# A change to a kernel

A Trainium2 kernel in raw Bass. Each change is traced through the code before it is run; then its result is given, and at the end why.

## The inputs

The reference program's inputs, by name, type and shape:

~~~text
L0_attn_x: float32 [8, 512, 128]
L0_attn_Wq: float32 [128, 1024]
L0_attn_Wk: float32 [128, 1024]
L0_attn_Wv: float32 [128, 1024]
L0_attn_Wo: float32 [1024, 128]
L0_attn_rel_emb: float32 [32, 16]
L0_ffn_gate_w: float32 [2, 128]
L0_ffn_w1: float32 [2, 128, 512]
L0_ffn_b1: float32 [2, 512]
L0_ffn_w2: float32 [2, 512, 128]
L0_ffn_b2: float32 [2, 128]
L0_ffn_sw1: float32 [128, 512]
L0_ffn_sb1: float32 [512]
L0_ffn_sw2: float32 [512, 128]
L0_ffn_sb2: float32 [128]
L0_c: float32 [8, 128]
L0_wmod: float32 [128, 768]
~~~

## The kernel

This version passes the check below. Parts that the changes do not touch are left out, as marked.

~~~python
from contextlib import ExitStack
import numpy as np
import concourse.bass as bass
from concourse import mybir
F32 = mybir.dt.float32
F16 = mybir.dt.float16
BF16 = mybir.dt.bfloat16
ALU = mybir.AluOpType
ACT = mybir.ActivationFunctionType
AXX = mybir.AxisListType.X
P = 128
B, S, D = 8, 512, 128
H, DK = 16, 64
TPB = S // P
TILES = B * TPB
PAIRS = H // 2
ITERS = B * PAIRS
RING = 3
UNROLL = 6
LOOPS = (ITERS - 4) // UNROLL
HID, EXPERTS = 512, 3
HC = HID // P
CHUNKS = EXPERTS * HC
EPS = 1e-5
# ... lines 25 to 29 left out
M_SCALE = 32.0
# ... lines 31 to 65 left out
def adaln_program(nc, ins, consts, out):
    x_d = ins["L0_attn_x"].rearrange("b s d -> (b s) d").rearrange("(t p) d -> p t d", p=P)
    out_d = out.rearrange("b s d -> (b s) d").rearrange("(t p) d -> p t d", p=P)
    bias_scratch = nc.dram_tensor("bias_scratch", (P, H, OFFS), F32, kind="Internal").ap()
    ctx = ExitStack()
    with ctx:
        ctx.enter_context(nc.allow_non_contiguous_dma(reason="small transposed vectors"))
        def sb(name, shape, dt=F32):
            return ctx.enter_context(nc.sbuf_tensor(name, shape, dt))
        def sem(name):
            return ctx.enter_context(nc.semaphore(name))
        bank = [ctx.enter_context(nc.psum_tensor(f"bank{i}", [P, 512], F32)) for i in range(8)]
        x = sb("x", [P, TILES * D])
        hT_hi = sb("hT_hi", [P, B * S], F16)
        hT_lo = sb("hT_lo", [P, B * S], F16)
# ... lines 81 to 83 left out
        attn_T = w_raw[:, 0:B * S]
        k_lo = sb("k_lo", [P, H * S], F16)
        exp_bias = sb("exp_bias", [P, H * BAND])
        pair_hi = sb("pair_hi", [P, 2 * S], F16)
        pair_lo = sb("pair_lo", [P, 2 * S], F16)
        q_hilo = sb("q_hilo", [P, RING * 2 * S], F16)
# ... lines 90 to 94 left out
        probs = sb("probs", [P, 2 * TPB * S])
# ... lines 96 to 100 left out
        ctxT = sb("ctxT", [P, S])
        ctxT_lo = sb("ctxT_lo", [P, S], F16)
        attn_part = sb("attn_part", [P, S])
        ident = sb("ident_sb", [P, P])
# ... lines 105 to 117 left out
        wmod = sb("wmod", [P, 6 * D])
        mod = sb("mod", [P, 6 * B])
        gates = sb("gates", [P, 2 * 4 * B])
        b1T = sb("b1T", [P, CHUNKS])
        b2T = sb("b2T", [P, EXPERTS + 2])
        b2g = sb("b2g", [P, B])
# ... lines 124 to 126 left out
        gate_lo = sb("gate_lo", [P, 2 * P], F16)
        stats = sb("stats", [P, TILES * 6])
        mean_var = sb("mean_var", [P, TILES * 2])
# ... lines 130 to 142 stand in the diff
         stored) = map(sem, ("consts_in", "x_in", "small_in", "attn_w_in", "ffn_w_in", "wmod_in", "bias_out",
                             "bias_in", "far_in", "spread_a", "spread_b", "stored"))
        mrow_in = [sem("mrow_in0"), sem("mrow_in1")]
        setup_dve = sem("setup_dve")
        setup_act = sem("setup_act")
        setup_pe = sem("setup_pe")
        w_hi_done, w_lo_done = sem("w_hi_done"), sem("w_lo_done")
        fills = sem("fills")
        far_rows = sem("far_rows")
        ln = [{k: sem(f"ln{ph}_{k}") for k in ("stats", "aggr", "eps", "rstd", "xn", "xT", "h32", "hi", "lo")}
              for ph in range(2)]
        (proj_done, scores_done, tops_done, top_done, topT_done, mrow_done, qkv_hi, qkv_lo, exp_done, band_done,
         lo_dve, lo_pool, pv_done, recip_done, norm_done, ctxT_done, ctx_out, ctx_lo, wo_done, wout_read,
# ... lines 156 to 162 stand in the diff
        block = ctx.enter_context(nc.Block())
        def st_bank(kt):
            return bank[kt % 2]
        def s_bank(t):
            return bank[2 + t % 2]
        PV, PROJ, TURN, WOUT = bank[4], bank[5], bank[6], bank[7]
        def slot(ring, hh):
            return (2 * ring + hh) * S
        def attention(eng, iteration):
            iteration(0, 0)
            iteration(1, 1)
            with eng.Fori(0, LOOPS) as j:
                for u in range(UNROLL):
# ... lines 176 to 181 stand in the diff
            (WQ, 1024, ins["L0_attn_Wq"]), (WK, 1024, ins["L0_attn_Wk"]), (WV, 1024, ins["L0_attn_Wv"]),
            (WO, 1024, ins["L0_attn_Wo"].rearrange("(g p) n -> p g n", p=P)),
            (W1, 1024, ins["L0_ffn_w1"].rearrange("e d h -> d e h")),
# ... lines 185 to 197 left out
        def w_view(o, n, src):
            t = w_raw[:, o:o + n]
            return t if len(src.shape) == 2 else t.rearrange("p (g n) -> p g n", n=src.shape[-1])
        @block.sync
        def _(sp):
            sp.dma_start(x[:, :].rearrange("p (t d) -> p t d", d=D), x_d).then_inc(x_in, 16)
            for o, n, src in w_pieces[:ATTN_PIECES]:
                sp.dma_start(w_view(o, n, src), src).then_inc(attn_w_in, 16)
            for o, n, src in w_pieces[ATTN_PIECES:]:
                sp.dma_start(w_view(o, n, src), src).then_inc(ffn_w_in, 16)
            sp.wait_ge(setup_act, 3)
            sp.dma_start(bias_scratch.rearrange("p h m -> h p m"),
                         eb_row[:, :].unsqueeze(1).to_broadcast([H, P, OFFS])).then_inc(bias_out, 16)
            sp.wait_ge(bias_out, 16)
            toeplitz = bass.AP(tensor=bias_scratch.tensor, offset=bias_scratch.offset + P - 1,
                               ap=[[H * OFFS - 1, P], [OFFS, H], [1, BAND]])
            sp.dma_start(exp_bias[:, :].rearrange("p (h c) -> p h c", h=H), toeplitz).then_inc(bias_in, 16)
            def max_row_in(n, ring, hh):
                sp.wait_ge(mrow_done, 2 * n + hh + 1)
# ... lines 217 to 219 left out
            def spread(dst, src, done):
                sp.dma_start(dst.rearrange("p (h c) -> p h c", h=2), src).then_inc(done, 16)
            def spread_q(n, ring):
                o = slot(ring, 0)
                sp.wait_ge(qkv_hi, 3 * n + 1)
                spread(q_hilo[0:DK, o:o + 2 * S], pair_hi[:, 0:S], spread_a)
                spread(q_ext[0:DK, o:o + 2 * S], pair_hi[:, 0:S], spread_b)
                sp.wait_ge(qkv_lo, 3 * n + 1)
                spread(q_hilo[DK:P, o:o + 2 * S], pair_lo[:, 0:S], spread_a)
            def spread_k(n, ring):
                o = slot(ring, 0)
                sp.wait_ge(qkv_hi, 3 * n + 2)
                spread(k_hihi[0:DK, o:o + 2 * S], pair_hi[:, S:2 * S], spread_a)
                spread(k_hihi[DK:P, o:o + 2 * S], pair_hi[:, S:2 * S], spread_a)
                sp.wait_ge(qkv_lo, 3 * n + 2)
                at = (((n + PAIRS) << 1) & (2 * PAIRS - 2)) << 9
                spread(k_lo[0:DK, bass.ds(at, 2 * S)], pair_lo[:, S:2 * S], spread_b)
            def iteration(it, i):
                max_row_in(it, i % RING, 1)
                if not is_at(it, ITERS - 2) and not is_at(it, ITERS - 1):
                    spread_q(it + 2, (i + 2) % RING)
                    spread_k(it + 2, (i + 2) % RING)
                if not is_at(it, ITERS - 1):
                    max_row_in(it + 1, (i + 1) % RING, 0)
            sp.wait_ge(far_in, 16 * 2 * RING)
            spread_q(0, 0)
            spread_k(0, 0)
            max_row_in(0, 0, 0)
# ... lines 248 to 260 stand in the diff
            pool.dma_start(cT[:, 0:B], ins["L0_c"].rearrange("b d -> d b")).then_inc(small_in, 16)
            pool.dma_start(rel[:, :], ins["L0_attn_rel_emb"]).then_inc(small_in, 16)
            pool.dma_start(relT[:, :], ins["L0_attn_rel_emb"].rearrange("n h -> h n")).then_inc(small_in, 16)
            pool.dma_start(rel_all[:, :].rearrange("p (n h) -> p n h", h=H),
                           bass.AP(tensor=ins["L0_attn_rel_emb"].tensor, offset=ins["L0_attn_rel_emb"].offset,
                                   ap=[[0, P], [H, BUCKETS], [1, H]])).then_inc(small_in, 16)
            pool.dma_start(wmod[:, :], ins["L0_wmod"]).then_inc(wmod_in, 16)
            pool.dma_start(b1T[:, 0:2 * HC].rearrange("p (e c) -> p e c", e=2),
                           ins["L0_ffn_b1"].rearrange("e (c p) -> p e c", p=P)).then_inc(small_in, 16)
            pool.dma_start(b1T[:, 2 * HC:3 * HC],
                           ins["L0_ffn_sb1"].rearrange("(c p) -> p c", p=P)).then_inc(small_in, 16)
            pool.dma_start(b2T[:, 0:2], ins["L0_ffn_b2"].rearrange("e p -> p e")).then_inc(small_in, 16)
            pool.dma_start(b2T[:, 2:3], ins["L0_ffn_sb2"].rearrange("(p o) -> p o", o=1)).then_inc(small_in, 16)
            pool.dma_start(gateT[:, :], ins["L0_ffn_gate_w"].rearrange("e p -> p e")).then_inc(small_in, 16)
# ... lines 275 to 292 stand in the diff
            def numerators(n, hh):
                g2 = ((n & (PAIRS - 1)) * 2 + hh) * BAND
                for kt in range(TPB):
                    q0, q1, c0 = band_of(kt)
                    o = (hh * TPB + kt) * S
                    pool.wait_ge(exp_done, 8 * n + 4 * hh + kt + 1)
                    at = ((g2 << kt) >> kt) + c0
                    pool.tensor_tensor(probs[:, o + q0:o + q1], probs[:, o + q0:o + q1],
                                       exp_bias[:, bass.ds(at, q1 - q0)], ALU.mult).then_inc(band_done, 1)
                    if kt in POOL_LO:
                        pool.wait_ge(band_done, 8 * n + 4 * hh + kt + 1)
                        pool.tensor_tensor(probs_lo[:, o:o + S], probs[:, o:o + S],
                                           probs[:, o:o + S].bitcast(BF16)[:, 1:2 * S:2],
                                           ALU.subtract).then_inc(lo_pool, 1)
            def context_lo(n):
                pool.wait_ge(ctx_out, n + 1)
                pool.tensor_tensor(ctxT_lo[:, :], ctxT[:, :], ctxT[:, :].bitcast(BF16)[:, 1:2 * S:2],
                                   ALU.subtract).then_inc(ctx_lo, 1)
            def add_pairs(m):
                y = attn_T[:, bass.ds(((m >> 2) & (B - 1)) * S, S)]
                pool.wait_ge(wout_read, m + 2)
                pool.wait_ge(summed, m + 1)
                pool.tensor_tensor(y, y, attn_part[:, :], ALU.add).then_inc(summed, 1)
            def iteration(it, i):
                if not is_at(it, 0) and not is_at(it, 1):
                    context_lo(it - 2)
                numerators(it, 0)
                numerators(it, 1)
                if i % 2 == 1 and not is_at(it, 1):
# ... lines 322 to 330 stand in the diff
            act.dma_start(onehot[:, :], consts["onehot"]).then_inc(consts_in, 16)
            act.dma_start(select[:, :], consts["select"]).then_inc(consts_in, 16)
            act.dma_start(rowmask[:, :], consts["rowmask"]).then_inc(consts_in, 16)
# ... lines 334 to 336 left out
            act.activation(cT[:, B:2 * B], cT[:, 0:B], ACT.Exp, scale=-1.0).then_inc(setup_act, 1)
            act.wait_ge(setup_pe, 1)
            act.activation(mod[:, :], PROJ[:, 0:6 * B], ACT.Copy).then_inc(setup_act, 1)
# ... lines 340 to 363 stand in the diff
            act.wait_ge(setup_dve, 12)
            act.activation(k_lo[DK:P, :].rearrange("p (a c) -> p a c", c=P),
                           far_tile[DK:P, :].unsqueeze(2).to_broadcast([DK, H * TPB, P]),
                           ACT.Copy).then_inc(far_rows, 1)
            def exponentials(n, hh, kts):
                for kt in kts:
                    if kt == 0 and not (isinstance(n, int) and n == 0):
                        act.wait_ge(pv_done, 2 * n - 1 + hh)
                    o = (hh * TPB + kt) * S
                    act.wait_ge(scores_done, 8 * n + 4 * hh + kt + 1)
                    act.activation(probs[:, o:o + S], st_bank(kt)[:, :], ACT.Exp).then_inc(exp_done, 1)
            def pair_hi_part(n, k):
# ... lines 376 to 379 left out
                act.activation(pair_hi[:, k * S:k * S + S], PROJ[:, :], ACT.Copy).then_inc(qkv_hi, 1)
            def v_hi_part(n, ring):
                act.wait_ge(proj_done, 3 * n + 3)
                o = ring * 2 * TPB * VP
                act.activation(v_hi[:, o:o + 2 * TPB * VP].rearrange("p (a c) -> p a c", c=VP)[:, :, 0:DK],
                               PROJ[:, :].rearrange("p (a c) -> p a c", c=DK), ACT.Copy).then_inc(qkv_hi, 1)
            def max_row_out(n, hh):
# ... lines 387 to 389 left out
                act.activation(max_row[:, hh * P:hh * P + P], TURN[0:TPB, 0:P], ACT.Copy,
                               scale=-1.0 / M_SCALE).then_inc(mrow_done, 1)
            def context_out(n):
                act.wait_ge(ctxT_done, n + 1)
                act.activation(ctxT[:, :], TURN[:, :], ACT.Copy).then_inc(ctx_out, 1)
            def attn_part_out(m):
                act.wait_ge(wo_done, 2 * m + 2)
                act.wait_ge(summed, m + 1)
                act.activation(attn_part[:, :], WOUT[:, :], ACT.Copy,
                               scale=gates[:, bass.ds((m >> 2) & (B - 1), 1)]).then_inc(wout_read, 1)
            def iteration(it, i):
                project, rate = not is_at(it, ITERS - 2) and not is_at(it, ITERS - 1), not is_at(it, ITERS - 1)
# ... lines 402 to 410 left out
                if i % 2 == 1 and not is_at(it, 1):
                    attn_part_out(it // 2 - 1 if isinstance(it, int) else (it >> 1) - 1)
# ... lines 413 to 416 left out
                if not is_at(it, 0):
# ... lines 418 to 420 left out
            v_hi_part(0, 0)
            max_row_out(0, 0)
            pair_hi_part(1, 0)
# ... lines 424 to 448 stand in the diff
            dve.reduce_max(rel_top[:, :], rel_all[:, :].rearrange("p (n h) -> p h n", h=H), AXX).then_inc(setup_dve, 1)
            dve.reduce_max(relT_ntop[:, :], relT[:, :], AXX).then_inc(setup_dve, 1)
            dve.wait_ge(setup_dve, 2)
            dve.tensor_scalar(relT_ntop[:, :], relT_ntop[:, :], -1.0, None, ALU.mult).then_inc(setup_dve, 1)
            dve.wait_ge(setup_act, 1)
            dve.tensor_scalar(cT[:, B:2 * B], cT[:, B:2 * B], 1.0, None, ALU.add).then_inc(setup_dve, 1)
            dve.wait_ge(setup_dve, 4)
            dve.reciprocal(cT[:, 2 * B:3 * B], cT[:, B:2 * B]).then_inc(setup_dve, 1)
            dve.wait_ge(setup_dve, 5)
            dve.tensor_tensor(cT[:, B:2 * B], cT[:, 0:B], cT[:, 2 * B:3 * B], ALU.mult).then_inc(setup_dve, 1)
            dve.wait_ge(setup_act, 2)
            dve.tensor_scalar(mod[:, B:2 * B], mod[:, B:2 * B], 1.0, None, ALU.add)
            dve.tensor_scalar(mod[:, 4 * B:5 * B], mod[:, 4 * B:5 * B], 1.0, None, ALU.add)
            for k, i in enumerate((2, 5)):
                raw = mod[:, i * B:i * B + B]
                o = k * 4 * B
                dve.tensor_scalar(gates[:, o + B:o + 2 * B], raw, -1.0, None, ALU.mult)
                dve.tensor_scalar(gates[:, o + 2 * B:o + 3 * B], raw, 0.0, 2.0, ALU.is_ge, ALU.mult)
                dve.drain()
                dve.tensor_tensor(gates[:, o + B:o + 2 * B], gates[:, o + B:o + 2 * B], raw, ALU.max)
                dve.tensor_scalar(gates[:, o + 2 * B:o + 3 * B], gates[:, o + 2 * B:o + 3 * B], -1.0, None, ALU.add)
                dve.drain()
                dve.tensor_scalar(gates[:, o + B:o + 2 * B], gates[:, o + B:o + 2 * B], 0.25, None, ALU.max)
                dve.drain()
# ... lines 473 to 491 stand in the diff
                dve.wait_ge(s["aggr"], TILES)
                dve.tensor_scalar(var_eps[:, :], mean_var[:, 1:2 * TILES:2], EPS, None, ALU.add).then_inc(s["eps"], 1)
                dve.wait_ge(s["rstd"], 1)
                with dve.Fori(0, B // 2) as j:
                    for par in range(2):
                        b = 2 * j + par
# ... lines 498 to 508 stand in the diff
                                  ALU.subtract).then_inc(w_lo_done, 1)
            dve.wait_ge(setup_pe, 3)
            dve.wait_ge(consts_in, 16 * 4)
            dve.tensor_tensor(far[:, 0:H], WOUT[:, 0:H], rel_top[:, :], ALU.subtract).then_inc(setup_dve, 1)
            dve.wait_ge(setup_dve, 8)
            dve.tensor_copy(far_hi[:, :], far[:, 0:H]).then_inc(setup_dve, 1)
            dve.wait_ge(setup_dve, 9)
            dve.tensor_tensor(far[:, H:2 * H], far[:, 0:H], far_hi[:, :], ALU.subtract).then_inc(wout_read, 1)
            dve.tensor_scalar(far[:, 2 * H:3 * H], far_hi[:, :], rowmask[:, 0:1], rowmask[:, 2:3],
                              ALU.mult, ALU.add).then_inc(setup_dve, 1)
            dve.wait_ge(setup_dve, 10)
            dve.scalar_tensor_tensor(far[:, 0:H], far[:, H:2 * H], rowmask[:, 1:2], far[:, 2 * H:3 * H],
                                     ALU.mult, ALU.add).then_inc(setup_dve, 1)
            dve.wait_ge(setup_dve, 11)
            dve.tensor_tensor(far_tile[:, :].rearrange("p (h j) -> p h j", j=TPB),
                              far[:, 0:H].unsqueeze(2).to_broadcast([P, H, TPB]),
                              rowmask[:, 3:3 + TPB].unsqueeze(1).to_broadcast([P, H, TPB]),
                              ALU.mult).then_inc(setup_dve, 1)
            dve.wait_ge(fills, 3)
            for e in range(2):
                sign = -1.0 if e == 0 else 1.0
                dve.tensor_scalar(ctx_n[:, e * P:e * P + P], ones[:, :], gateT[:, e:e + 1], sign, ALU.mult, ALU.mult)
# ... lines 531 to 538 left out
            dve.tensor_scalar(b2g[:, :], gates[:, 4 * B:5 * B], b2T[:, 4:5], None, ALU.mult).then_inc(setup_dve, 1)
            for k, (o, n, _) in enumerate(w_pieces[ATTN_PIECES:]):
                dve.wait_ge(w_hi_done, ATTN_PIECES + k + 1)
                dve.tensor_tensor(w_part(w_lo, o, n), w_source(o, n), w_part(w_hi, o, n),
                                  ALU.subtract).then_inc(w_lo_done, 1)
            def top(n, hh, t):
# ... lines 545 to 547 left out
                dve.reduce_max(row_max[:, hh * TPB + t:hh * TPB + t + 1], s_bank(t)[:, :], AXX).then_inc(top_done, 1)
            def lo(n, hh, kt):
# ... lines 550 to 553 left out
                dve.tensor_tensor(probs_lo[:, o:o + S], probs[:, o:o + S],
                                  probs[:, o:o + S].bitcast(BF16)[:, 1:2 * S:2], ALU.subtract).then_inc(lo_dve, 1)
            def pair_lo_part(n, k):
                dve.wait_ge(qkv_hi, 3 * n + k + 1)
                dve.tensor_tensor(pair_lo[:, k * S:k * S + S], PROJ[:, :], pair_hi[:, k * S:k * S + S],
                                  ALU.subtract).then_inc(qkv_lo, 1)
            def v_lo_part(n, ring):
                dve.wait_ge(qkv_hi, 3 * n + 3)
                o, ol = ring * 2 * TPB * VP, ring * 2 * TPB * DK
                dve.tensor_tensor(v_lo[:, ol:ol + 2 * TPB * DK].rearrange("p (a c) -> p a c", c=DK),
                                  PROJ[:, :].rearrange("p (a c) -> p a c", c=DK),
                                  v_hi[:, o:o + 2 * TPB * VP].rearrange("p (a c) -> p a c", c=VP)[:, :, 0:DK],
                                  ALU.subtract).then_inc(qkv_lo, 1)
            def normalise(n, hh):
                pvv = PV[:, 0:TPB * (DK + 1)].rearrange("p (t c) -> p t c", c=DK + 1)
                dve.wait_ge(pv_done, 2 * n + hh + 1)
# ... lines 570 to 573 left out
                dve.tensor_tensor(ctx_n[:, :].rearrange("p (t c) -> p t c", c=P)[:, :, hh * DK:hh * DK + DK],
                                  pvv[:, :, 0:DK], recip[:, :].unsqueeze(2).to_broadcast([P, TPB, DK]),
                                  ALU.mult).then_inc(norm_done, 1)
            def iteration(it, i):
# ... lines 578 to 584 left out
                if not is_at(it, 0):
# ... lines 586 to 588 left out
                for kt in DVE_LO:
                    lo(it, 0, kt)
# ... lines 591 to 598 left out
                if not is_at(it, 0):
                    normalise(it - 1, 1)
                for kt in DVE_LO:
                    lo(it, 1, kt)
# ... lines 603 to 605 left out
            for t in range(TPB):
                top(0, 0, t)
            pair_lo_part(1, 0)
# ... lines 609 to 637 stand in the diff
            pe.wait_ge(setup_dve, 6)
            for i in range(6):
                mm = pe.matmul(PROJ[:, i * B:i * B + B], wmod[:, i * D:i * D + D], cT[:, B:2 * B],
                               start=True, stop=True)
            mm.then_inc(setup_pe, 1)
# ... lines 643 to 650 stand in the diff
                        pe.wait_ge(s["h32"], 2 * j)
# ... lines 652 to 660 stand in the diff
                    pe.wait_ge(qkv_lo, 3 * n + count)
                h_hi, h_lo = hT_hi[:, bass.ds(b * S, S)], hT_lo[:, bass.ds(b * S, S)]
                pe.matmul(PROJ[:, :], w_hi[:, bass.ds(w + g * P, P)], h_hi, start=True, stop=False)
                pe.matmul(PROJ[:, :], w_lo[:, bass.ds(w + g * P, P)], h_hi, start=False, stop=False)
                pe.matmul(PROJ[:, :], w_hi[:, bass.ds(w + g * P, P)], h_lo, start=False,
                          stop=True).then_inc(proj_done, 1)
            def v_proj(n):
                b, g = (n >> 3) & (B - 1), n & (PAIRS - 1)
                pe.wait_ge(qkv_lo, 3 * n + 2)
                wv_hi, wv_lo = w_hi[:, bass.ds(WV + g * P, P)], w_lo[:, bass.ds(WV + g * P, P)]
                for t in range(TPB):
                    o = PROJ[:, t * P:t * P + P]
                    h_hi, h_lo = hT_hi[:, bass.ds(b * S + t * P, P)], hT_lo[:, bass.ds(b * S + t * P, P)]
                    pe.matmul(o, h_hi, wv_hi, start=True, stop=False)
                    pe.matmul(o, h_hi, wv_lo, start=False, stop=False)
                    mm = pe.matmul(o, h_lo, wv_hi, start=False, stop=True)
                mm.then_inc(proj_done, 1)
            def rough_scores(n, ring, hh, t):
                idx = 8 * n + 4 * hh + t
                o = slot(ring, hh)
                if not (isinstance(n, int) and n == 0) or hh or t >= 2:
                    pe.wait_ge(top_done, idx - 1)
                if hh == 0 and t == 0:
                    pe.wait_ge(spread_a, 64 * n + 64)
                pe.matmul(s_bank(t)[:, :], q_hilo[:, o + t * P:o + t * P + P], k_hihi[:, o:o + S],
                          start=True, stop=True).then_inc(tops_done, 1)
            def scores(n, ring, hh, kt):
                idx = 8 * n + 4 * hh + kt
                o = slot(ring, hh)
                if not (isinstance(n, int) and n == 0) or hh or kt >= 2:
                    pe.wait_ge(exp_done, idx - 1)
# ... lines 692 to 700 left out
            def turn_tops(n, hh):
                pe.wait_ge(top_done, 8 * n + 4 * hh + 4)
# ... lines 703 to 709 left out
                pe.transpose(TURN[0:TPB, 0:P], row_max[:, hh * TPB:hh * TPB + TPB], ident[:, :]).then_inc(topT_done, 1)
            def attend(n, ring, hh):
                pe.wait_ge(lo_dve, (2 * n + hh + 1) * len(DVE_LO))
                pe.wait_ge(lo_pool, (2 * n + hh + 1) * len(POOL_LO))
                pe.wait_ge(qkv_lo, 3 * n + 3)
                if not (is_at(n, 0) and hh == 0):
                    pe.wait_ge(norm_done, 2 * n + hh)
                for t in range(TPB):
                    o = t * (DK + 1)
                    for kt in range(TPB):
# ... lines 720 to 725 left out
                        mm = pe.matmul(PV[:, o:o + DK + 1], probs_lo[:, pcol:pcol + P], vh, start=False,
                                       stop=kt == TPB - 1)
                mm.then_inc(pv_done, 1)
            def turn_context(n):
                pe.wait_ge(norm_done, 2 * n + 2)
                if is_at(n, ITERS - 1):
                    pe.wait_ge(ctx_out, ITERS - 1)
                elif is_at(n, ITERS - 2):
                    pe.wait_ge(mrow_done, 2 * ITERS)
                else:
                    pe.wait_ge(mrow_done, 2 * n + 5)
                for t in range(TPB):
                    mm = pe.transpose(TURN[:, t * P:t * P + P], ctx_n[:, t * P:t * P + P], ident[:, :])
                mm.then_inc(ctxT_done, 1)
            def out_product(n, odd):
                g = n & (PAIRS - 1)
                c_hi = ctxT[:, :].bitcast(BF16)[:, 1:2 * S:2]
                pe.wait_ge(ctx_lo, n + 1)
                if not odd:
                    pe.wait_ge(wout_read, (n >> 1) + 1)
                pe.matmul(WOUT[:, :], w_hi[:, bass.ds(WO + g * P, P)], c_hi, start=not odd, stop=False)
                pe.matmul(WOUT[:, :], w_lo[:, bass.ds(WO + g * P, P)], c_hi, start=False, stop=False)
                pe.matmul(WOUT[:, :], w_hi[:, bass.ds(WO + g * P, P)], ctxT_lo[:, :], start=False,
                          stop=odd).then_inc(wo_done, 1)
            def iteration(it, i):
# ... lines 751 to 785 left out
                if after:
                    turn_context(it - 1)
            pe.wait_ge(ln[0]["lo"], B)
            pe.wait_ge(w_lo_done, ATTN_PIECES)
            pe.wait_ge(setup_dve, 8)
# ... lines 791 to 800 left out
            rough_scores(0, 0, 1, 0)
            rough_scores(0, 0, 1, 1)
            pe.wait_ge(far_in, 16 * 2 * RING)
# ... lines 804 to 821 stand in the diff
                if e == 2:
                    x_hi, x_lo = hT_hi[:, bass.ds(b * S, S)], hT_lo[:, bass.ds(b * S, S)]
                else:
                    x_hi, x_lo = xm[:, 2 * e * S:2 * e * S + S], xm[:, (2 * e + 1) * S:(2 * e + 2) * S]
                    if c % HC == 0:
                        pe.wait_ge(masked, 4 * b + 2 * e + 2)
# ... lines 828 to 833 stand in the diff
                pe.matmul(hb[:, :], w_lo[:, w:w + P], x_hi, start=False, stop=False)
                pe.matmul(hb[:, :], w_hi[:, w:w + P], x_lo, start=False, stop=True).then_inc(up_done, 1)
            def down(b, c):
                e = (2, 0, 1)[c // HC]
                w = W2 + (e * HC + c % HC) * D
# ... lines 839 to 855 stand in the diff
                    pe.matmul(bank[3][:, :], g_hi, h_hi, start=e == 0, stop=False)
# ... lines 857 to 872 stand in the diff
def kernel(**inputs):
    import concourse.bacc as bacc
    from concourse.bass_utils import run_bass_kernel_spmd
# ... lines 876 to 884 left out
    out = nc.dram_tensor("out_y", (B, S, D), F32, kind="ExternalOutput").ap()
# ... lines 886 to 888 left out
~~~

## The check

Each version is built for the chip and then run in the instruction-level simulator with its race detector on. The run must end, and the outputs must be finite and agree with the reference within bounds. A version can fail by a data race, a semaphore race, a deadlock, NaN or inf, wrong values, a read of memory that it has not written, or a refusal by the build. The simulator fills memory that was never written with NaN and refuses most reads of bytes that still belong to an earlier tile.

## Change 1, to the kernel above

~~~diff
--- before.py
+++ after.py
@@ -130,13 +130,13 @@
         var_eps = sb("var_eps", [P, TILES])
         minus_half = sb("minus_half", [P, TILES])
         rstd = sb("rstd", [P, TILES])
-        xn = probs[:, 0:2 * S]
-        h32 = probs[:, 2 * S:4 * S]
-        hid = probs[:, 4 * S:8 * S]
+        xn = [probs[:, 0:2 * S], pair_hi[:, :].bitcast(F32)]
+        h32 = [probs[:, 2 * S:4 * S], pair_lo[:, :].bitcast(F32)]
+        hid = probs[:, 0:4 * S]
         hid_lo = probs_lo[:, 0:4 * S]
         xm = probs_lo[:, 4 * S:8 * S]
         moe_T = ctx_n
-        x_out = q_hilo[:, :].bitcast(F32)
+        back_T = ctxT
         def mod_col(i, b):
             return mod[:, bass.ds(i * B + b, 1)]
         (consts_in, x_in, small_in, attn_w_in, ffn_w_in, wmod_in, bias_out, bias_in, far_in, spread_a, spread_b,
@@ -156,7 +156,7 @@
          summed) = map(sem, ("proj_done", "scores_done", "tops_done", "top_done", "topT_done", "mrow_done", "qkv_hi",
                              "qkv_lo", "exp_done", "band_done", "lo_dve", "lo_pool", "pv_done", "recip_done",
                              "norm_done", "ctxT_done", "ctx_out", "ctx_lo", "wo_done", "wout_read", "summed"))
-        attn_back, resid = sem("attn_back"), sem("resid")
+        back_in, attn_back, resid = sem("back_in"), sem("attn_back"), sem("resid")
         (gate_done, masked, up_done, hid_done, hid_lo_done, down_done, moe_done, moe_back, y_done) = map(
             sem, ("gate_done", "masked", "up_done", "hid_done", "hid_lo_done", "down_done", "moe_done", "moe_back",
                   "y_done"))
@@ -176,6 +176,12 @@
                     iteration(UNROLL * j + 2 + u, 2 + u)
             iteration(ITERS - 2, ITERS - 2)
             iteration(ITERS - 1, ITERS - 1)
+        def batches(eng, experts):
+            experts(0, 0)
+            with eng.Fori(0, B // 2 - 1) as j:
+                for u in range(2):
+                    experts(2 * j + 1 + u, (1 + u) % 2)
+            experts(B - 1, 1)
         def is_at(it, n):
             return isinstance(it, int) and it == n
         w_pieces = [
@@ -248,13 +254,10 @@
             spread_q(1, 1)
             spread_k(1, 1)
             attention(sp, iteration)
-            with sp.Fori(0, B // 2) as j:
-                for par in range(2):
-                    b = 2 * j + par
-                    sp.wait_ge(y_done, b + 1)
-                    sp.dma_start(out_d[:, bass.ds(b * TPB, TPB), :],
-                                 x_out[:, par * S:par * S + S].rearrange("p (t d) -> p t d", d=D)
-                                 ).then_inc(stored, 16)
+            with sp.Fori(0, B) as b:
+                sp.wait_ge(y_done, b + 1)
+                sp.dma_start(out_d[:, bass.ds(b * TPB, TPB), :],
+                             x[:, bass.ds(b * S, S)].rearrange("p (t d) -> p t d", d=D)).then_inc(stored, 16)
             sp.wait_ge(stored, 16 * B)
         @block.gpsimd
         def _(pool):
@@ -275,18 +278,27 @@
             pool.memset(minus_half[:, :], -0.5).then_inc(fills, 1)
             pool.memset(v_hi[:, :], 1.0).then_inc(fills, 1)
             pool.memset(ones[:, :], 1.0).then_inc(fills, 1)
-            def layernorm(ph):
-                s = ln[ph]
+            def layernorm():
+                s = ln[0]
                 pool.wait_ge(s["eps"], 1)
                 pool.tensor_tensor(rstd[:, :], var_eps[:, :], minus_half[:, :], ALU.pow).then_inc(s["rstd"], 1)
                 with pool.Fori(0, B // 2) as j:
                     for par in range(2):
                         b = 2 * j + par
                         pool.wait_ge(s["hi"], b + 1)
-                        pool.tensor_tensor(hT_lo[:, bass.ds(b * S, S)], h32[:, par * S:par * S + S],
+                        pool.tensor_tensor(hT_lo[:, bass.ds(b * S, S)], h32[0][:, par * S:par * S + S],
                                            hT_hi[:, bass.ds(b * S, S)], ALU.subtract).then_inc(s["lo"], 1)
+            def second_layernorm(b, par):
+                s = ln[1]
+                o = par * TPB
+                pool.wait_ge(s["eps"], b + 1)
+                pool.tensor_tensor(rstd[:, o:o + TPB], var_eps[:, o:o + TPB], minus_half[:, 0:TPB],
+                                   ALU.pow).then_inc(s["rstd"], 1)
+                pool.wait_ge(s["hi"], b + 1)
+                at = bass.ds(b * S, S)
+                pool.tensor_tensor(hT_lo[:, at], h32[1][:, :], hT_hi[:, at], ALU.subtract).then_inc(s["lo"], 1)
             pool.wait_ge(fills, 1)
-            layernorm(0)
+            layernorm()
             pool.wait_ge(w_lo_done, len(w_pieces))
             pool.memset(attn_T, 0.0).then_inc(summed, 1)
             pool.wait_ge(bias_in, 16)
@@ -322,9 +334,13 @@
                     add_pairs(it // 2 - 1 if isinstance(it, int) else (it >> 1) - 1)
             attention(pool, iteration)
             context_lo(ITERS - 2)
+            second_layernorm(0, 0)
             context_lo(ITERS - 1)
             add_pairs(ITERS // 2 - 1)
-            layernorm(1)
+            def experts(b, par):
+                if not is_at(b, B - 1):
+                    second_layernorm(b + 1, 1 - par)
+            batches(pool, experts)
         @block.scalar
         def _(act):
             act.dma_start(ident[:, :], consts["ident"]).then_inc(consts_in, 16)
@@ -340,24 +356,39 @@
             act.wait_ge(setup_pe, 2)
             act.wait_ge(setup_dve, 4)
             act.activation(eb_row[:, :], TURN[0:H, 0:OFFS], ACT.Exp, bias=relT_ntop[:, 0:1]).then_inc(setup_act, 1)
-            def layernorm(ph):
-                s = ln[ph]
-                shift, scale = (0, 1) if ph == 0 else (3, 4)
+            def layernorm():
+                s = ln[0]
                 with act.Fori(0, B // 2) as j:
                     for par in range(2):
                         b = 2 * j + par
                         act.wait_ge(s["xT"], b + 1)
                         act.wait_ge(s["lo"], 2 * j)
-                        act.activation(h32[:, par * S:par * S + S], bank[par][:, :], ACT.Identity,
-                                       bias=mod_col(shift, b), scale=mod_col(scale, b)).then_inc(s["h32"], 1)
+                        act.activation(h32[0][:, par * S:par * S + S], bank[par][:, :], ACT.Identity,
+                                       bias=mod_col(0, b), scale=mod_col(1, b)).then_inc(s["h32"], 1)
                         act.wait_ge(s["h32"], b + 1)
-                        act.activation(hT_hi[:, bass.ds(b * S, S)], h32[:, par * S:par * S + S],
+                        act.activation(hT_hi[:, bass.ds(b * S, S)], h32[0][:, par * S:par * S + S],
                                        ACT.Copy).then_inc(s["hi"], 1)
+            def second_layernorm(b):
+                s = ln[1]
+                act.wait_ge(s["xT"], b + 1)
+                if not is_at(b, 0):
+                    act.wait_ge(s["lo"], b)
+                act.activation(h32[1][:, :], PROJ[:, :], ACT.Identity,
+                               bias=mod_col(3, b), scale=mod_col(4, b)).then_inc(s["h32"], 1)
+                act.wait_ge(s["h32"], b + 1)
+                act.activation(hT_hi[:, bass.ds(b * S, S)], h32[1][:, :], ACT.Copy).then_inc(s["hi"], 1)
+            def back_copy(b):
+                act.wait_ge(summed, 1 + (b + 1) * (PAIRS // 2))
+                if is_at(b, 1):
+                    act.wait_ge(wo_done, ITERS)
+                else:
+                    act.wait_ge(attn_back, b)
+                act.activation(back_T[:, :], attn_T[:, bass.ds(b * S, S)], ACT.Copy).then_inc(back_in, 1)
             act.wait_ge(attn_w_in, 16 * ATTN_PIECES)
             for o, n, _ in w_pieces[:ATTN_PIECES]:
                 act.activation(w_part(w_hi, o, n), w_source(o, n), ACT.Copy).then_inc(w_hi_done, 1)
             act.wait_ge(setup_dve, 7)
-            layernorm(0)
+            layernorm()
             act.wait_ge(ffn_w_in, 16 * (len(w_pieces) - ATTN_PIECES))
             for o, n, _ in w_pieces[ATTN_PIECES:]:
                 act.activation(w_part(w_hi, o, n), w_source(o, n), ACT.Copy).then_inc(w_hi_done, 1)
@@ -424,25 +455,32 @@
             pair_hi_part(1, 1)
             v_hi_part(1, 1)
             attention(act, iteration)
+            second_layernorm(0)
             context_out(ITERS - 1)
-            attn_part_out(ITERS // 2 - 1)
-            layernorm(1)
-            with act.Fori(0, B // 2) as j:
-                for par in range(2):
-                    b = 2 * j + par
-                    for c in range(CHUNKS):
-                        e = (2, 0, 1)[c // HC]
-                        act.wait_ge(up_done, CHUNKS * b + c + 1)
-                        if c >= 4:
-                            act.wait_ge(down_done, CHUNKS * b + c - 3)
-                        else:
-                            act.wait_ge(down_done, CHUNKS * b)
-                        act.activation(hid[:, (c % 4) * S:(c % 4) * S + S], bank[c % 2][:, :], ACT.Relu,
-                                       bias=b1T[:, e * HC + c % HC:e * HC + c % HC + 1]).then_inc(hid_done, 1)
-                    act.wait_ge(down_done, CHUNKS * b + CHUNKS)
+            def experts(b, par):
+                for c in range(CHUNKS):
+                    if c == 2 and is_at(b, 0):
+                        attn_part_out(ITERS // 2 - 1)
+                    if c == 3 and not is_at(b, B - 1):
+                        back_copy(b + 1)
+                    if c == 10 and not is_at(b, B - 1):
+                        second_layernorm(b + 1)
+                    e = (2, 0, 1)[c // HC]
+                    act.wait_ge(up_done, CHUNKS * b + c + 1)
+                    if c >= 4:
+                        act.wait_ge(down_done, CHUNKS * b + c - 3)
+                    elif is_at(b, 0):
+                        act.wait_ge(pv_done, 2 * ITERS - 1)
+                    else:
+                        act.wait_ge(down_done, CHUNKS * b)
+                    act.activation(hid[:, (c % 4) * S:(c % 4) * S + S], bank[c % 2][:, :], ACT.Relu,
+                                   bias=b1T[:, e * HC + c % HC:e * HC + c % HC + 1]).then_inc(hid_done, 1)
+                act.wait_ge(down_done, CHUNKS * b + CHUNKS)
+                if not is_at(b, 0):
                     act.wait_ge(moe_back, b)
-                    act.activation(moe_T[:, :], bank[2][:, :], ACT.Identity, bias=b2g[:, bass.ds(b, 1)],
-                                   scale=gates[:, bass.ds(4 * B + b, 1)]).then_inc(moe_done, 1)
+                act.activation(moe_T[:, :], bank[2][:, :], ACT.Identity, bias=b2g[:, bass.ds(b, 1)],
+                               scale=gates[:, bass.ds(4 * B + b, 1)]).then_inc(moe_done, 1)
+            batches(act, experts)
         @block.vector
         def _(dve):
             dve.wait_ge(small_in, 16 * 9)
@@ -473,19 +511,12 @@
                 last = dve.tensor_tensor(gates[:, o:o + B], gates[:, o + B:o + 2 * B],
                                          gates[:, o + 2 * B:o + 3 * B], ALU.mult)
             last.then_inc(setup_dve, 1)
-            def layernorm(ph):
-                s = ln[ph]
-                with dve.Fori(0, B // 2) as j:
-                    for par in range(2):
-                        b = 2 * j + par
-                        xb = x[:, bass.ds(b * S, S)]
-                        if ph == 1:
-                            dve.wait_ge(attn_back, b + 1)
-                            dve.tensor_tensor(xb, xb, bank[2 + par][:, :], ALU.add).then_inc(resid, 1)
-                            dve.wait_ge(resid, b + 1)
-                        for t in range(TPB):
-                            dve.bn_stats(stats[:, bass.ds((b * TPB + t) * 6, 6)],
-                                         x[:, bass.ds(b * S + t * P, P)]).then_inc(s["stats"], 1)
+            def layernorm():
+                s = ln[0]
+                with dve.Fori(0, TILES // 8) as j:
+                    for k in range(8):
+                        dve.bn_stats(stats[:, bass.ds((8 * j + k) * 6, 6)],
+                                     x[:, bass.ds((8 * j + k) * P, P)]).then_inc(s["stats"], 1)
                 dve.wait_ge(s["stats"], TILES)
                 for n in range(TILES):
                     dve.bn_aggr(mean_var[:, 2 * n:2 * n + 2], stats[:, 6 * n:6 * n + 6]).then_inc(s["aggr"], 1)
@@ -498,11 +529,35 @@
                         dve.wait_ge(s["xT"], 2 * j)
                         for t in range(TPB):
                             n = b * TPB + t
-                            dve.tensor_scalar(xn[:, par * S + t * P:par * S + t * P + P],
+                            dve.tensor_scalar(xn[0][:, par * S + t * P:par * S + t * P + P],
                                               x[:, bass.ds(b * S + t * P, P)], mean_var[:, bass.ds(2 * n, 1)],
                                               rstd[:, bass.ds(n, 1)], ALU.subtract, ALU.mult).then_inc(s["xn"], 1)
+            def add_attention(b):
+                dve.wait_ge(attn_back, b + 1)
+                xb = x[:, bass.ds(b * S, S)]
+                dve.tensor_tensor(xb, xb, PROJ[:, :], ALU.add).then_inc(resid, 1)
+            def row_stats(b, par):
+                for t in range(TPB):
+                    o = (par * TPB + t) * 6
+                    dve.bn_stats(stats[:, o:o + 6], x[:, bass.ds(b * S + t * P, P)]).then_inc(ln[1]["stats"], 1)
+            def variances(b, par):
+                s = ln[1]
+                for t in range(TPB):
+                    n = par * TPB + t
+                    dve.bn_aggr(mean_var[:, 2 * n:2 * n + 2], stats[:, 6 * n:6 * n + 6]).then_inc(s["aggr"], 1)
+                dve.wait_ge(s["aggr"], (b + 1) * TPB)
+                o = par * TPB
+                dve.tensor_scalar(var_eps[:, o:o + TPB], mean_var[:, 2 * o + 1:2 * (o + TPB):2], EPS, None,
+                                  ALU.add).then_inc(s["eps"], 1)
+            def normalise_rows(b, par):
+                dve.wait_ge(ln[1]["rstd"], b + 1)
+                for t in range(TPB):
+                    n = par * TPB + t
+                    dve.tensor_scalar(xn[1][:, t * P:t * P + P], x[:, bass.ds(b * S + t * P, P)],
+                                      mean_var[:, 2 * n:2 * n + 1], rstd[:, n:n + 1], ALU.subtract,
+                                      ALU.mult).then_inc(ln[1]["xn"], 1)
             dve.wait_ge(x_in, 16)
-            layernorm(0)
+            layernorm()
             for k, (o, n, _) in enumerate(w_pieces[:ATTN_PIECES]):
                 dve.wait_ge(w_hi_done, k + 1)
                 dve.tensor_tensor(w_part(w_lo, o, n), w_source(o, n), w_part(w_hi, o, n),
@@ -609,29 +664,49 @@
             pair_lo_part(1, 1)
             attention(dve, iteration)
             normalise(ITERS - 1, 0)
+            add_attention(0)
+            dve.wait_ge(resid, 1)
+            row_stats(0, 0)
+            dve.wait_ge(ln[1]["stats"], TPB)
+            variances(0, 0)
             normalise(ITERS - 1, 1)
-            layernorm(1)
-            with dve.Fori(0, B // 2) as j:
-                for par in range(2):
-                    b = 2 * j + par
-                    dve.wait_ge(gate_done, b + 1)
-                    for e in range(2):
-                        for k, src in enumerate((hT_hi, hT_lo)):
-                            o = (2 * e + k) * S
-                            dve.scalar_tensor_tensor(xm[:, o:o + S], bank[3][:, :], 0.0,
-                                                     src[:, bass.ds(b * S, S)],
-                                                     ALU.is_gt if e == 1 else ALU.is_le,
-                                                     ALU.mult).then_inc(masked, 1)
-                    for c in range(CHUNKS):
-                        o = (c % 4) * S
-                        dve.wait_ge(hid_done, CHUNKS * b + c + 1)
-                        dve.tensor_tensor(hid_lo[:, o:o + S], hid[:, o:o + S],
-                                          hid[:, o:o + S].bitcast(BF16)[:, 1:2 * S:2],
-                                          ALU.subtract).then_inc(hid_lo_done, 1)
-                    dve.wait_ge(moe_back, b + 1)
-                    dve.wait_ge(stored, 32 * j)
-                    dve.tensor_tensor(x_out[:, par * S:par * S + S], x[:, bass.ds(b * S, S)], bank[4][:, :],
-                                      ALU.add).then_inc(y_done, 1)
+            normalise_rows(0, 0)
+            def mask(b, e):
+                dve.wait_ge(gate_done, b + 1)
+                for k, src in enumerate((hT_hi, hT_lo)):
+                    o = (2 * e + k) * S
+                    dve.scalar_tensor_tensor(xm[:, o:o + S], bank[3][:, :], 0.0, src[:, bass.ds(b * S, S)],
+                                             ALU.is_gt if e == 1 else ALU.is_le, ALU.mult).then_inc(masked, 1)
+            def block_output(b):
+                dve.wait_ge(moe_back, b + 1)
+                xb = x[:, bass.ds(b * S, S)]
+                dve.tensor_tensor(xb, xb, bank[4][:, :], ALU.add).then_inc(y_done, 1)
+            def experts(b, par):
+                more = not is_at(b, B - 1)
+                for c in range(CHUNKS):
+                    o = (c % 4) * S
+                    if c == 6 and more:
+                        dve.wait_ge(resid, b + 2)
+                    if c == 7 and more:
+                        dve.wait_ge(ln[1]["stats"], (b + 2) * TPB)
+                    dve.wait_ge(hid_done, CHUNKS * b + c + 1)
+                    dve.tensor_tensor(hid_lo[:, o:o + S], hid[:, o:o + S],
+                                      hid[:, o:o + S].bitcast(BF16)[:, 1:2 * S:2],
+                                      ALU.subtract).then_inc(hid_lo_done, 1)
+                    if c < 2:
+                        mask(b, c)
+                    if c == 3 and not is_at(b, 0):
+                        block_output(b - 1)
+                    if c == 5 and more:
+                        add_attention(b + 1)
+                    if c == 6 and more:
+                        row_stats(b + 1, 1 - par)
+                    if c == 7 and more:
+                        variances(b + 1, 1 - par)
+                    if c == 8 and more:
+                        normalise_rows(b + 1, 1 - par)
+            batches(dve, experts)
+            block_output(B - 1)
         @block.tensor
         def _(pe):
             pe.wait_ge(wmod_in, 16)
@@ -643,8 +718,8 @@
             pe.wait_ge(consts_in, 16 * 4)
             pe.matmul(TURN[0:H, 0:OFFS], rel[:, :], onehot[:, :], start=True, stop=True).then_inc(setup_pe, 1)
             pe.matmul(WOUT[:, 0:H], select[:, :], rel[:, :], start=True, stop=True).then_inc(setup_pe, 1)
-            def layernorm(ph):
-                s = ln[ph]
+            def layernorm():
+                s = ln[0]
                 with pe.Fori(0, B // 2) as j:
                     for par in range(2):
                         b = 2 * j + par
@@ -652,9 +727,19 @@
                         pe.wait_ge(s["xn"], TPB * b + TPB)
                         for t in range(TPB):
                             o = par * S + t * P
-                            mm = pe.transpose(bank[par][:, t * P:t * P + P], xn[:, o:o + P], ident[:, :])
+                            mm = pe.transpose(bank[par][:, t * P:t * P + P], xn[0][:, o:o + P], ident[:, :])
                         mm.then_inc(s["xT"], 1)
-            layernorm(0)
+            def turn_back(b, src):
+                for t in range(TPB):
+                    mm = pe.transpose(PROJ[:, t * P:t * P + P], src[:, t * P:t * P + P], ident[:, :])
+                mm.then_inc(attn_back, 1)
+            def turn_rows(b):
+                pe.wait_ge(resid, b + 1)
+                pe.wait_ge(ln[1]["xn"], TPB * b + TPB)
+                for t in range(TPB):
+                    mm = pe.transpose(PROJ[:, t * P:t * P + P], xn[1][:, t * P:t * P + P], ident[:, :])
+                mm.then_inc(ln[1]["xT"], 1)
+            layernorm()
             def q_or_k(n, w, count):
                 b, g = (n >> 3) & (B - 1), n & (PAIRS - 1)
                 if not (isinstance(n, int) and n == 0 and count == 0):
@@ -804,18 +889,11 @@
             pe.wait_ge(far_rows, 1)
             attention(pe, iteration)
             out_product(ITERS - 2, odd=False)
+            pe.wait_ge(qkv_lo, 3 * ITERS)
+            pe.wait_ge(summed, 1 + PAIRS // 2)
+            turn_back(0, attn_T[:, 0:S])
             attend(ITERS - 1, (ITERS - 1) % RING, 1)
-            turn_context(ITERS - 1)
-            out_product(ITERS - 1, odd=True)
-            pe.wait_ge(summed, ITERS // 2 + 1)
-            for b in range(B):
-                if b >= 2:
-                    pe.wait_ge(resid, b - 1)
-                for t in range(TPB):
-                    o = b * S + t * P
-                    mm = pe.transpose(bank[2 + b % 2][:, t * P:t * P + P], attn_T[:, o:o + P], ident[:, :])
-                mm.then_inc(attn_back, 1)
-            layernorm(1)
+            turn_rows(0)
             def up(b, c):
                 e = (2, 0, 1)[c // HC]
                 w = W1 + e * HID + (c % HC) * P
@@ -828,6 +906,8 @@
                 hb = bank[c % 2]
                 if c >= 2:
                     pe.wait_ge(hid_done, CHUNKS * b + c - 1)
+                elif is_at(b, 0):
+                    pe.wait_ge(exp_done, 8 * ITERS)
                 else:
                     pe.wait_ge(hid_done, CHUNKS * b)
                 pe.matmul(hb[:, :], w_hi[:, w:w + P], x_hi, start=True, stop=False)
@@ -839,17 +919,16 @@
                 o = (c % 4) * S
                 h_hi = hid[:, o:o + S].bitcast(BF16)[:, 1:2 * S:2]
                 pe.wait_ge(hid_lo_done, CHUNKS * b + c + 1)
-                if c == 0:
+                if c == 0 and not is_at(b, 0):
                     pe.wait_ge(moe_done, b)
                 pe.matmul(bank[2][:, :], w_hi[:, w:w + P], h_hi, start=c == 0, stop=False)
                 pe.matmul(bank[2][:, :], w_lo[:, w:w + P], h_hi, start=False, stop=False)
                 pe.matmul(bank[2][:, :], w_hi[:, w:w + P], hid_lo[:, o:o + S], start=False,
                           stop=c == CHUNKS - 1).then_inc(down_done, 1)
-            pe.wait_ge(ln[1]["lo"], B)
-            pe.wait_ge(w_lo_done, len(w_pieces))
-            pe.wait_ge(setup_dve, 13)
-            with pe.Fori(0, B) as b:
-                pe.wait_ge(masked, 4 * b)
+            def gate(b):
+                pe.wait_ge(ln[1]["lo"], b + 1)
+                if not is_at(b, 0):
+                    pe.wait_ge(masked, 4 * b)
                 for e in range(2):
                     g_hi, g_lo = gate_hi[:, e * P:e * P + P], gate_lo[:, e * P:e * P + P]
                     h_hi, h_lo = hT_hi[:, bass.ds(b * S, S)], hT_lo[:, bass.ds(b * S, S)]
@@ -857,16 +936,40 @@
                     pe.matmul(bank[3][:, :], g_lo, h_hi, start=False, stop=False)
                     mm = pe.matmul(bank[3][:, :], g_hi, h_lo, start=False, stop=e == 1)
                 mm.then_inc(gate_done, 1)
+            def turn_moe(b):
+                pe.wait_ge(moe_done, b + 1)
+                if is_at(b, 0):
+                    pe.wait_ge(norm_done, 2 * ITERS)
+                else:
+                    pe.wait_ge(y_done, b)
+                for t in range(TPB):
+                    mm = pe.transpose(bank[4][:, t * P:t * P + P], moe_T[:, t * P:t * P + P], ident[:, :])
+                mm.then_inc(moe_back, 1)
+            def experts(b, par):
+                more = not is_at(b, B - 1)
+                gate(b)
+                if is_at(b, 0):
+                    turn_context(ITERS - 1)
                 for c in range(CHUNKS + 2):
                     if c < CHUNKS:
                         up(b, c)
+                    if c == 1 and is_at(b, 0):
+                        out_product(ITERS - 1, odd=True)
                     if c >= 2:
                         down(b, c - 2)
-                pe.wait_ge(moe_done, b + 1)
-                pe.wait_ge(y_done, b)
-                for t in range(TPB):
-                    mm = pe.transpose(bank[4][:, t * P:t * P + P], moe_T[:, t * P:t * P + P], ident[:, :])
-                mm.then_inc(moe_back, 1)
+                    if c == 2 and not is_at(b, 0):
+                        turn_moe(b - 1)
+                    if c == 4 and more:
+                        pe.wait_ge(back_in, b + 1)
+                        pe.wait_ge(ln[1]["h32"], b + 1)
+                        turn_back(b + 1, back_T)
+                    if c == 11 and more:
+                        turn_rows(b + 1)
+            pe.wait_ge(w_lo_done, len(w_pieces))
+            pe.wait_ge(setup_dve, 13)
+            pe.wait_ge(top_done, 8 * ITERS)
+            batches(pe, experts)
+            turn_moe(B - 1)
 _INS = ['L0_attn_x', 'L0_attn_Wq', 'L0_attn_Wk', 'L0_attn_Wv', 'L0_attn_Wo', 'L0_attn_rel_emb', 'L0_ffn_gate_w',
         'L0_ffn_w1', 'L0_ffn_b1', 'L0_ffn_w2', 'L0_ffn_b2', 'L0_ffn_sw1', 'L0_ffn_sb1', 'L0_ffn_sw2', 'L0_ffn_sb2',
         'L0_c', 'L0_wmod']
~~~

### Trace

1. Hunks in order.
- Aliases: `xn[1]` and `h32[1]` are fp32 views of `pair_hi` and `pair_lo`, `hid` moves to `probs[:, 0:4*S]`, `back_T = ctxT`, and `x_out` goes.
- Semaphore `back_in`; helper `batches`.
- SP stores batch b from `x`.
- Pool: `layernorm()` and `second_layernorm(b, par)`.
- Act: `second_layernorm`, `back_copy`, new `experts`.
- DVE: `add_attention`, `row_stats`, `variances`, `normalise_rows`, `mask`, `block_output`.
- PE: `turn_back`, `turn_rows`, `gate`, `turn_moe`, interleaved `experts`. PROJ (bank 5) carries both turns; banks 0-4 keep their expert roles.

2. Views and legality. `pair_hi` is [P, 1024] fp16, so its F32 view is [P, 512], exactly S columns. The removed `x_out` used the same kind of cast. The `par=1` slice `mean_var[:, 9:16:2]` has 4 elements, matching `var_eps[:, 4:8]`. Pool touches only SBUF in its new lines, and every PSUM write stays within one 2 KiB bank.

3. Loop cover. `batches` gives b=0, then j=0..2 gives 1..6, then 7, with par 0,1,0,1,0,1,0,1. For b=1 the value is an expression, so `is_at` is false.

4. Does the expression form lose a wait in `turn_moe(b - 1)` at b=1? It takes `y_done >= 0`, not `norm_done >= 128`, before overwriting PV (bank 4). PE had already executed `turn_context(ITERS - 1)`, which holds `pe.wait_ge(norm_done, 2 * n + 2)` = 128. The lost wait is redundant.

5. May `pair_hi` be overwritten by `normalise_rows(0, 0)`? Its old readers are the n=63 spread DMAs and DVE's own subtraction. `rough_scores(63)` waits `spread_a >= 64*63+64`, four DMAs of 16 per pair, the full count. DVE reaches this write after `pv_done` 128, so after those PE waits. The `spread_b` readers (`q_ext`, `k_lo`) are needed by `scores`, whose waiting lines are left out; no printed line shows a hole.
`h32[1]` is written only after `xT`, further down the same chain.

6. PROJ sequence for b=0. PE waits `qkv_lo >= 192`, so the last DVE subtraction from PROJ, itself behind Act's copy, is complete. `summed >= 5` covers the memset and m=0..3, all of batch 0. `turn_back(0)` gives `attn_back` 1; DVE adds and gives `resid` 1; `turn_rows(0)` waits `resid` 1 and `xn` 4; Act waits `xT` 1 and gives `h32` 1. At c=4 PE waits `h32 >= 1` before `turn_back(1)`. Middle trip b=3: `h32 >= 4`, then `attn_back` 5, DVE `resid` 5, `turn_rows(4)` with `xn >= 20`. Every write to bank 5 follows its previous reader.

7. Tail order on b=0: does a cycle exist? PE runs `out_product(62)`, `turn_back(0)`, `attend(63,1)`, `turn_rows(0)`. `attend(63,1)` needs `norm_done` 127, which DVE gives before `add_attention(0)`. DVE's `normalise(63,1)` needs `pv_done` 128, available from that attend without `turn_rows`. Pool runs `context_lo(62)` before `second_layernorm(0,0)`; its `eps` 1 precedes `normalise(63,1)`. Act produces `hi` 1 after `xT` 1, Pool `lo` 1, then `gate(0)` and `turn_context(63)` go; Act `context_out(63)`, Pool `context_lo(63)`, PE `out_product(63)` at c=1. Act at c=2 waits `wo_done` 64 and `summed` 32, both available. Pool `add_pairs(31)` then needs `wout_read` 33: one setup increment and 32 outputs. No cycle.

8. `back_T`: `back_copy(1)` has integer b=1 and waits `wo_done >= 64`; `out_product(63)` itself waited `ctx_lo` 64, so Pool's and PE's reads of `ctxT` are over. For b=2..7 `attn_back >= b` means `turn_back(b-1)` finished. `back_copy(7)` needs `summed` 33, reached after `add_pairs(31)`. PE in `experts(b)` needs `back_in >= b+1`, precisely the count left by `back_copy(b+1)`.

9. Mid-batch cycle at c=10. Act waits `xT` 2 before hidden chunk 10. PE gives it at c=11 after `up(0,11)` (`hid_done >= 10`, Act chunks 0..9) and `down(0,9)` (`hid_lo_done >= 10`). DVE chunk 9 follows `normalise_rows(1)` at c=8, needing `rstd` 2, which Pool gives after `eps` 2 from c=7. Pool had only step 7's work ahead. DVE at c=5 needs `attn_back` 2, given at PE c=4 after `down(0,2)`. All of it advances.

10. First expert writes over attention memory. `hid` chunks 0-3 wait `pv_done >= 127`, completion of `attend(63,0)`, the last reader of that half. `hid_lo` follows `hid_done`, hence the same. `xm` is the other half of `probs_lo`; `mask` waits `gate_done`, and PE matmuls complete in program order by the Trainium skill's TensorE account, so `attend(63,1)` is past. Banks 0 and 1 wait `exp_done` 512; banks 2 and 3 follow `top_done` 512.

11. Later batches. `hid` at c<4 waits `down_done >= 12*b`. `gate(b)` waits `masked >= 4*b`, protecting bank 3. Bank 2 is protected by `moe_done >= b` at `down(b,0)`. `moe_T` at b>=1 waits `moe_back >= b`, given by `turn_moe(b-1)` at c=2. Bank 4 is rewritten only when `y_done` covers the prior batch. Last trip: `block_output(6)` runs in `experts(7)` at c=3, `turn_moe(7)` waits `y_done` 7, and `block_output(7)` closes with `y_done` 8.

12. Reused small tiles. Is a DVE result read stale by DVE? `resid`, `stats` and `aggr` are each waited before `row_stats`, `bn_aggr` and the EPS add, as the Trainium skill demands for same-engine read-after-write. `var_eps` slot reuse two batches on follows `rstd`; Pool's `rstd` rewrite for batch b+2 needs an `eps` that DVE raises after reading batch b. `xn[1]` for b+1 follows `attn_back` b+2, after `turn_rows(b)`. `h32[1]` waits `lo >= b`.

13. Store: `x` batch b has no writer after `y_done` b+1, so removing the `stored` wait from DVE is sound; the final `stored >= 128` covers eight DMAs of 16.

14. Weighing: no fault appeared. The riskiest access is `normalise_rows(0, 0)` over `pair_hi`, covered by the spread waits behind `pv_done`, with the `spread_b` part unseen. A pass is forecast.

Verdict before the run: it passes the check (chance of passing: 87 in 100).

### Result

The version passed the check.

## Why change 1 passed

A near version deadlocked:

~~~text
DeadlockException: Deadlock detected!
simulate(): machine quiescent with 7 timeline(s) still parked — deadlock:
  The program has branches, so an instruction said to be still to come may never run.
  Core 0: ACT is stuck at I-2303 (EventSemaphore, just before kernel.py:386): summed (Sem159) is 33 and must be >= 34. Everything found on this core that adds to it has run; PL I-1292 (TensorTensor, kernel.py:327) is the last in program order.
  Core 0: PL is stuck at I-1323 (TensorTensor, kernel.py:295): ln1_eps (Sem132) is 7 and must be >= 8. DVE I-3698 (TensorScalarPtr, kernel.py:550) adds 1 on each pass of its loop, and DVE is stuck in that loop at I-3749; 1 more instruction would add to it.
[cut]
~~~

From that version to this one:

~~~diff
--- before.py
+++ after.py
@@ -379,5 +379,5 @@
                 act.activation(hT_hi[:, bass.ds(b * S, S)], h32[1][:, :], ACT.Copy).then_inc(s["hi"], 1)
             def back_copy(b):
-                act.wait_ge(summed, 2 + (b + 1) * TPB)
+                act.wait_ge(summed, 1 + (b + 1) * (PAIRS // 2))
                 if is_at(b, 1):
                     act.wait_ge(wo_done, ITERS)
@@ -891,5 +891,5 @@
             out_product(ITERS - 2, odd=False)
             pe.wait_ge(qkv_lo, 3 * ITERS)
-            pe.wait_ge(summed, 1 + TPB)
+            pe.wait_ge(summed, 1 + PAIRS // 2)
             turn_back(0, attn_T[:, 0:S])
             attend(ITERS - 1, (ITERS - 1) % RING, 1)
~~~

The place most easily broken is the last threshold on `summed`. Pool raises that semaphore once at `pool.memset(attn_T, 0.0)` and once per `add_pairs(m)`. The calls inside `iteration` at odd trips from 3 to 63 give m = 0..30, and the call after the attention loop gives m = 31. The total is therefore 33. Batch b owns m = 4b to 4b+3, from `(m >> 2) & (B - 1)`, so it is complete at 1 + 4(b+1).

`act.wait_ge(summed, 1 + (b + 1) * (PAIRS // 2))` asks exactly that: 9 at b = 1 and 33 at b = 7.

The near version asked `2 + (b + 1) * TPB`, which is 34 at b = 7. Its message says that ACT is stuck because `summed` "is 33 and must be >= 34", with every adder already run. For b = 1..6 it asked one too many, 10 to 30, which 33 still meets, so the hang came in `experts(6)`. Pool waiting for `ln1_eps` 8 is likely downstream: ACT produces no further hidden chunks, so DVE cannot reach `variances(7, 1)`.

The PE edit changes no value: `1 + TPB` and `1 + PAIRS // 2` are both 5. The rule, that a wait may not exceed the increments that can arrive, comes from the code and the message.

The trace in hindsight. Step 8 decided it: "`back_copy(7)` needs `summed` 33, reached after `add_pairs(31)`". One memset and 32 adds give 33, the very count in the near version's message. Step 6's `summed >= 5` for batch 0 also recounts.

Step 5 left the `spread_b` readers of `pair_hi` and `pair_lo` to waits in left-out lines of `scores`; the pass shows no race there in the simulator and settles nothing about a chip. Step 7's `wo_done` 64 rests partly on PE's left-out `iteration` body; the run ended, so that count was reached.

To carry over. When a per-batch wait is put on a semaphore that an earlier phase raises, count all its increments, the initial memset and the tail call included, and compare the total with the threshold of the last batch, since an excess of one can be met by every earlier batch.
